# A change to a kernel

A Trainium2 kernel in raw Bass. Each change is traced through the code before it is run; then its result is given, and at the end why.

## The inputs

The reference program's inputs, by name, type and shape:

~~~text
x: float32 [16, 128, 256]
ctx_1024: float32 [16, 128, 256]
L0_attn_Q_w: float32 [16, 256, 64]
L0_attn_Q_b: float32 [16, 64]
L0_attn_K_w: float32 [16, 256, 64]
L0_attn_K_b: float32 [16, 64]
L0_attn_V_w: float32 [16, 256, 64]
L0_attn_V_b: float32 [16, 64]
L0_attn_O_w: float32 [16, 64, 256]
L0_attn_O_b: float32 [256]
L0_xattn_Wq: float32 [256, 1024]
L0_xattn_Wkv: float32 [256, 2048]
L0_xattn_Wout: float32 [1024, 256]
L0_xattn_bout: float32 [256]
L0_ffn_gate_w: float32 [8, 256]
L0_ffn_up_w: float32 [8, 256, 256]
L0_ffn_up_b: float32 [8, 256]
L0_ffn_down_w: float32 [8, 256, 256]
L0_ffn_down_b: float32 [8, 256]
L0_ffn_sh_up_w: float32 [256, 256]
L0_ffn_sh_up_b: float32 [256]
L0_ffn_sh_down_w: float32 [256, 256]
L0_ffn_sh_down_b: float32 [256]
~~~

## The kernel

This version passes the check below. Parts that the changes do not touch are left out, as marked.

~~~python
from contextlib import ExitStack
import concourse.bass as bass
from concourse import mybir
F32 = mybir.dt.float32
F32R = mybir.dt.float32r
U32 = mybir.dt.uint32
I32 = mybir.dt.int32
ALU = mybir.AluOpType
ACT = mybir.ActivationFunctionType
AX = mybir.AxisListType
P = 128
SEQS, S, D = 16, 128, 256
HEADS, DH = 16, 64
TOK = SEQS * S
KT = D // P
GROUP = 512
G = TOK // GROUP
GT = GROUP // P
QUADS = HEADS // 4
UNITS = QUADS * G
SLOTS = 2 * UNITS
SPQ = 2 * G
QW = 4 * DH
NX = 9
NE = 8
SCALE = DH ** -0.5
NEG = -1.0e30
EPS = 1e-5
ROOT_GUESS = float(0x5f3759df)
NEWTON = 3
INNER = HEADS * DH
IT = INNER // P
Q, K, V, O = range(4)
PARTS = (slice(Q, V), slice(V, O), slice(O, O + 1))
EPQ = NX // (QUADS - 1)
LAG = 2
CROSS, X2_TURN, ROUTE = 2, 5, 6
FRONT_STEPS = 46
BODY_STEPS = 55
def slices(i, n):
    return slice(i * n, (i + 1) * n)
def decoder_program(nc, x, x_t, ctx_t_in, w_quads, w_cross, w_experts, w_gate, col_bias, row_bias, down_bias,
                    out):
    st = ExitStack()
    with st:
        def sb(name, shape, dt=F32):
            return st.enter_context(nc.sbuf_tensor(name, shape, dt))
        def sem(name):
            return st.enter_context(nc.semaphore(name))
        xt_hi = sb("xt_hi", [P, KT, TOK], F32R)
        xt_lo = sb("xt_lo", [P, KT, TOK], F32R)
        xacc = sb("xacc", [P, TOK // P, D])
        w_raw = sb("w_raw", [P, 4, KT, QW])
        w_hi = sb("w_hi", [P, 4, KT, QW], F32R)
        w_lo = sb("w_lo", [P, 4, KT, QW], F32R)
# ... lines 56 to 58 left out
        ot_hi = sb("ot_hi", [P, 2, GROUP], F32R)
        ot_lo = sb("ot_lo", [P, 2, GROUP], F32R)
# ... lines 61 to 107 left out
        ctx_t = w_flat[:, 2 * GROUP:4 * GROUP].rearrange("p (k n) -> p k n", k=KT)
        x2 = qkv[:, 0:2 * GROUP].rearrange("p (t n) -> p t n", t=GT)
        x2_t = qkv[:, 4 * GROUP:6 * GROUP].rearrange("p (k n) -> p k n", k=KT)
        yacc = qkv[:, 2 * GROUP:4 * GROUP].rearrange("p (t n) -> p t n", t=GT)
        hid = [probs[:, b, :, :] for b in range(2)]
        yout = probs_t[:, :, :].rearrange("p a n -> p (a n)").rearrange("p (t n) -> p t n", t=GT)
        hid_hi = [ot_hi[:, :, :], w_hi[:, 0:2, :, :].rearrange("p a k n -> p a (k n)")]
        hid_lo = [ot_lo[:, :, :], w_lo[:, 0:2, :, :].rearrange("p a k n -> p a (k n)")]
        bank = [st.enter_context(nc.psum_tensor(f"bank{i}", [P, GROUP], F32)) for i in range(8)]
        sc_bank = bank[0:2]
        tr_bank = bank[2:4]
        pv_bank = bank[4]
        pj_bank = bank[5:7]
        up_bank = [bank[0:2], bank[2:4]]
        dn_bank = bank[4:6]
        fr_bank = bank[6:8]
# ... lines 124 to 135 left out
        ex_split = [sem("up_split"), sem("down_split")]
        proj_qk, proj_v, proj_o = sem("proj_qk"), sem("proj_v"), sem("proj_o")
        qk_ready, v_ready, o_added = sem("qk_ready"), sem("v_ready"), sem("o_added")
        scores, masked, exped = sem("scores"), sem("masked"), sem("exped")
        rsum_ready, probs_ready = sem("rsum_ready"), sem("probs_ready")
        transposed, pt_a, pt_b = sem("transposed"), sem("pt_a"), sem("pt_b")
        pv_done, ot_hi_ready, ot_ready = sem("pv_done"), sem("ot_hi_ready"), sem("ot_ready")
        dve_step = sem("dve_step")
        cross_done, cross_used = sem("cross_done"), sem("cross_used")
        x2_ready, x2_tp, x2_t_ready, x2_split = sem("x2_ready"), sem("x2_tp"), sem("x2_t_ready"), sem("x2_split")
        logit_done, shift_ready, exp_ready, comb_ready = (sem("logit_done"), sem("shift_ready"),
                                                          sem("exp_ready"), sem("comb_ready"))
        comb_tp, comb_t_ready = sem("comb_tp"), sem("comb_t_ready")
        bias_done, bias_used = sem("bias_done"), sem("bias_used")
        up_done, silu_done, hid_hi_done, hid_ready = sem("up_done"), sem("silu_done"), sem("hid_hi_done"), sem("hid_ready")
        down_done, down_used, y_ready = sem("down_done"), sem("down_used"), sem("y_ready")
        block = st.enter_context(nc.Block())
        def wait_apart(eng, semaphore, value, *more):
# ... lines 154 to 160 left out
        def v_bias(s):
            return cols[:, bass.ds(s.qo2 * 2 + (2 * IT + s.pp), 1)]
# ... lines 163 to 166 left out
        class Slot:
# ... lines 168 to 181 left out
                s.oproj = s.pp == 1 and (full or p >= 3)
                s.gn = (pl // 2 + 1) % G
                s.qn = t + (pl // 2 + 1) // G
                s.qo2 = t + (pl // 2 - 1) // G
                s.go = (pl // 2 - 1) % G
                s.qo = t + (pl // 2 - 1) // G
            def n(s, per_slot, c):
                return s.t * (SPQ * per_slot) + (s.pl * per_slot + c)
            def u(s, per_unit, c):
                return s.t * (G * per_unit) + (s.pl // 2 * per_unit + c)
        def all_slots(eng, emit, behind={}):
            for p in range(3):
                emit(Slot(0, p))
                behind.get(p, lambda: None)()
            with eng.Fori(0, QUADS - 1) as t:
                for pl in range(3, 3 + SPQ):
                    emit(Slot(t, pl))
            for pl in range(3, SPQ + 2):
                emit(Slot(QUADS - 1, pl))
                behind.get((QUADS - 1) * SPQ + pl, lambda: None)()
        @block.sync
        def _(sp):
            def load_xt(b):
                src = x_t[:, slices(b, GROUP)].rearrange("(k p) n -> p k n", p=P)
                sp.dma_start(xt_raw[b], src).then_inc(in_xt[b], 16)
            load_xt(0)
            for i, part in enumerate(PARTS):
                sp.dma_start(w_raw[:, part, :, :], w_quads[0, :, part, :, :]).then_inc(in_quad[i], 16)
                if i < 2:
                    load_xt(i + 1)
            load_xt(3)
            for b in range(G):
                if b > 0:
                    sp.wait_ge(wvo_step, b)
                sp.dma_start(ex_raw[:, :, :], w_cross[b]).then_inc(in_cross, 16)
                sp.wait_ge(xt_ready, b + 1)
                sp.dma_start(xacc[:, slices(b, GT), :], x[slices(b, GROUP), :].rearrange("(t p) d -> p t d", p=P)
                             ).then_inc(in_x[b], 16)
            sp.wait_ge(wvo_step, G)
            with sp.Fori(1, QUADS) as t:
                for i, part in enumerate(PARTS):
                    sp.wait_ge(w_split[i], t)
                    src = w_quads[bass.ds(t, 1), :, part, :, :].rearrange("o p a k n -> (o p) a k n")
                    sp.dma_start(w_raw[:, part, :, :], src).then_inc(in_raw[i], 16)
                for e3 in range(EPQ):
                    e = t * EPQ + (e3 - EPQ)
                    for i in range(2):
                        src = w_experts[i, bass.ds(e, 1), :, :].rearrange("e p n -> (e p) n")
                        sp.dma_start(ex_raw[:, i, :], src).then_inc(in_ex[i], 16)
                    wait_apart(sp, ex_split[0], e + 1, ex_split[1], e + 1)
            def load_ctx(g):
                src = ctx_t_in[:, bass.ds(g * GROUP, GROUP)].rearrange("(k p) n -> p k n", p=P)
                sp.dma_start(ctx_t, src).then_inc(in_ctx, 16)
            def store(g):
                sp.wait_ge(y_ready, g + 1)
                dst = out[bass.ds(g * GROUP, GROUP), :].rearrange("(t p) d -> p t d", p=P)
                sp.dma_start(dst, yout).then_inc(out_done, 16)
            for i in range(3):
                sp.wait_ge(w_split[i], QUADS)
            load_ctx(0)
            with sp.Fori(0, G - 1) as g:
                sp.wait_ge(cross_done, g * 2 + 2)
                load_ctx(g + 1)
                store(g)
            store(G - 1)
            sp.wait_ge(out_done, 16 * G)
        @block.gpsimd
        def _(pool):
            nc.gpsimd.memset(ident[:, :], 0.0).then_inc(pool_step, 1)
            nc.gpsimd.memset(mask[:, :], 0.0).then_inc(pool_step, 1)
            pool.wait_ge(pool_step, 2)
            nc.gpsimd.affine_select(out=ident[:, :], in_=ident[:, :], compare_op=ALU.not_equal, fill=1.0, base=0,
                                    pattern=[[-1, P]], channel_multiplier=1).then_inc(consts_ready, 1)
            nc.gpsimd.affine_select(out=mask[:, :], in_=mask[:, :], compare_op=ALU.is_ge, fill=NEG, base=0,
                                    pattern=[[-1, P]], channel_multiplier=1).then_inc(consts_ready, 1)
            nc.gpsimd.iota(iota8[:, :, :], pattern=[[0, GT], [1, NE]], base=0, channel_multiplier=0,
                           allow_small_or_imprecise_dtypes=True).then_inc(consts_ready, 1)
            pool.wait_ge(in_bcast, 16)
            for b in range(G):
                tile = xacc[:, slices(b, GT), :]
                pool.wait_ge(in_x[b], 16)
                nc.gpsimd.tensor_tensor(tile, tile, bcast[:, 0:D].unsqueeze(1).to_broadcast([P, GT, D]), ALU.add
                                        ).then_inc(x_ready, 1)
            def split(hi, lo, raw, half, done):
                nc.gpsimd.tensor_copy(hi, raw).then_inc(half, 1)
                pool.wait_ge(half, done[1])
                nc.gpsimd.tensor_tensor(lo, raw, hi.bitcast(F32), ALU.subtract).then_inc(done[0], 1)
            steps_per_quad = len(PARTS) + 2 * EPQ
            def split_part(t, i, step):
                wait_apart(pool, in_raw[i], t * 16, (proj_qk, proj_v, proj_o)[i], t * (G * (4, 2, 2)[i]))
                part = PARTS[i]
                split(w_hi[:, part, :, :], w_lo[:, part, :, :], w_raw[:, part, :, :], pool_half,
                      (w_split[i], (t - 1) * steps_per_quad + step))
            with pool.Fori(1, QUADS) as t:
                split_part(t, 0, 1)
                split_part(t, 1, 2)
                for e3 in range(EPQ):
                    for i, (hi, lo) in enumerate(((up_hi, up_lo), (down_hi, down_lo))):
                        e = t * EPQ + (e3 - EPQ)
                        wait_apart(pool, in_ex[i], e * 16 + 16)
                        split(hi[:, bass.ds(e, 1), :].rearrange("p e n -> p (e n)"),
                              lo[:, bass.ds(e, 1), :].rearrange("p e n -> p (e n)"), ex_raw[:, i, :], pool_half,
                              (ex_split[i], (t - 1) * steps_per_quad + (2 * e3 + i + 3)))
                split_part(t, 2, steps_per_quad)
            with pool.Fori(0, G) as g:
                for e in range(NX):
                    pool.wait_ge(hid_hi_done, g * NX + (e + 1))
                    nc.gpsimd.tensor_tensor(hid_lo[e % 2], hid[e % 2], hid_hi[e % 2].bitcast(F32),
                                            ALU.subtract).then_inc(hid_ready, 1)
        @block.tensor
        def _(pe):
            def project_qk(part, pair, g, o):
                for k in range(KT):
                    mm = three(pe, o, w_hi[:, part, k, slices(pair, P)], w_lo[:, part, k, slices(pair, P)],
                               xt_hi[:, k, slices(g, GROUP)], xt_lo[:, k, slices(g, GROUP)], k == 0, k == KT - 1)
                mm.then_inc(proj_qk, 1)
            def project_v(half, g, o):
# ... lines 299 to 304 left out
            def project_o(half, o):
                for j in range(2):
                    tok = slices(half * 2 + j, P)
                    for k in range(KT):
                        mm = three(pe, o[:, slices(j, D)], ot_hi[:, k, tok], ot_lo[:, k, tok],
                                   w_hi[:, O, k, :], w_lo[:, O, k, :], k == 0, k == KT - 1)
                mm.then_inc(proj_o, 1)
            pe.wait_ge(xt_ready, 1)
            pe.wait_ge(w_split[0], 1)
# ... lines 314 to 322 left out
            def cross_weights(r):
                pe.wait_ge(in_cross, 16 * (r + 1))
                for i in range(2):
                    for m in range(KT):
                        mm = pe.matmul(bank[7][:, slices(m, D)], ex_raw[:, 0, i * D + m * P:i * D + (m + 1) * P],
                                       ex_raw[:, 1, slices(i, D)], start=(r == 0 and i == 0 and m == 0),
                                       stop=(r == G - 1 and i == 1), skip_group_check=True)
                mm.then_inc(wvo_step, 1)
            def slot(s):
                def fill(f):
                    o = pj_bank[0 if s.static == SLOTS + 1 else f % 2][:, :]
                    if s.pp == 0 and s.proj:
                        if f < 2:
                            pe.wait_ge(v_ready, s.u(2, f + 1))
                            if s.static is None or s.static >= 4:
                                pe.wait_ge(o_added, s.u(2, f - 3))
                        else:
                            pe.wait_ge(qk_ready, s.u(4, 4 + f - 1))
                        if f == 0 and s.static is not None and s.gn > 0:
                            pe.wait_ge(xt_ready, s.gn + 1)
                        if f == 0 and s.gn == 0:
                            pe.wait_ge(w_split[0], s.qn + 1)
                        project_qk((Q, K)[f // 2], f % 2, s.gn, o)
                    if s.pp == 1 and f < 2 and s.proj:
                        pe.wait_ge(qk_ready, s.u(4, 4 + 3 + f))
                        if f == 0 and s.gn == 0:
                            pe.wait_ge(w_split[1], s.qn + 1)
                        project_v(f, s.gn, o)
                    if s.oproj and f >= 2:
                        if s.proj:
                            pe.wait_ge(v_ready, s.u(2, 2 + f - 1))
                        elif s.static == SLOTS + 1 and f == 3:
                            pe.wait_ge(o_added, s.u(2, -1))
                        else:
                            pe.wait_ge(o_added, s.u(2, f - 1 - 4))
                        if f == 2:
                            pe.wait_ge(ot_ready, s.u(2, 0))
                            if s.go == 0:
                                pe.wait_ge(w_split[2], s.qo + 1)
                        project_o(f - 2, o)
                def score(h):
                    if h == 0:
                        pe.wait_ge(qk_ready, s.u(4, 4))
                    if s.first > 0 or s.static is None:
                        pe.wait_ge(masked, s.n(8, -4 + 4 * h))
                    for j in range(GT):
                        rows_h = slices(h, DH)
                        mm = pe.matmul(sc_bank[h][:, slices(j, P)], qt[s.ub][rows_h, s.pp, slices(j, P)],
                                       kt[s.ub][rows_h, s.pp, slices(j, P)], start=True, stop=True)
                    mm.then_inc(scores, 1)
# ... lines 373 to 384 left out
                if s.back:
                    turn(1)
                if s.front:
                    score(1)
                fill(1)
                fill(2)
                if s.back:
                    pe.wait_ge(pt_a, s.n(1, 0))
                    pe.wait_ge(pt_b, s.n(1, 0))
                    pe.wait_ge(v_ready, s.u(2, 2 if s.pp == 1 else 0))
                    if s.static is None or s.static >= 2:
                        pe.wait_ge(ot_ready, s.n(1, -1))
                    vb = vv[s.ub if s.pp == 1 else 1 - s.ub]
# ... lines 398 to 403 left out
                fill(3)
            def cross(g, half):
                if half == 0:
                    pe.wait_ge(in_ctx, g * 16 + 16)
                    pe.wait_ge(wvo_ready, 1)
                if isinstance(g, int) and g == 0:
                    o = fr_bank[1]
                    if half == 1:
                        pe.wait_ge(cross_used, 1)
                else:
                    o = fr_bank[half]
                    pe.wait_ge(bias_used, g * 2)
                for j in range(2):
                    for k in range(KT):
                        mm = pe.matmul(o[:, slices(j, D)], ctx_t[:, k, slices(2 * half + j, P)], wvo[:, k, :],
                                       start=(k == 0), stop=(k == KT - 1))
                mm.then_inc(cross_done, 1)
            def x2_turn(g):
                pe.wait_ge(x2_ready, g + 1)
                if isinstance(g, int) and g == 0:
                    pe.wait_ge(o_added, 2 * UNITS - 2)
                for k in range(KT):
                    for j in range(GT):
                        mm = pe.transpose(fr_bank[k][:, slices(j, P)], x2[:, j, slices(k, P)], ident[:, :])
                mm.then_inc(x2_tp, 1)
            def route(g):
                pe.wait_ge(x2_t_ready, g * 2 + 2)
                for j in range(GT):
                    for k in range(KT):
                        mm = pe.matmul(fr_bank[0][:, slices(j, NE)], x2_t[:, k, slices(j, P)], gate[:, k, :],
                                       start=(k == 0), stop=(k == KT - 1))
                mm.then_inc(logit_done, 1)
            def comb_turn(g):
                pe.wait_ge(comb_ready, g + 1)
                for j in range(GT):
                    mm = pe.matmul(fr_bank[1][0:NX, slices(j, P)], comb[:, j, :], ident[:, :], start=True, stop=True)
                mm.then_inc(comb_tp, 1)
            def bias(g):
                pe.wait_ge(comb_t_ready, g + 1)
                for j in range(GT):
                    mm = pe.matmul(fr_bank[j // 2][:, slices(j % 2, D)], comb_t[:, slices(j, P)], down_b[:, :],
                                   start=True, stop=True)
                    if j % 2 == 1:
                        mm.then_inc(bias_done, 1)
            def up(g, e):
                if e == 0:
                    pe.wait_ge(x2_split, g + 1)
                if isinstance(g, int) and g == 0 and e < 2:
                    if e == 0:
                        pe.wait_ge(masked, 8 * SLOTS)
                        pe.wait_ge(pt_a, SLOTS)
                        pe.wait_ge(pt_b, SLOTS)
                        pe.wait_ge(ex_split[0], NX)
                        pe.wait_ge(ex_split[1], NX)
                else:
                    before = {0: 0, 1: -1}.get(e, e - 1)
                    pe.wait_ge(silu_done, g * (2 * NX) + 2 * before)
                for m in range(2):
                    for k in range(KT):
                        c = slice(k * D + m * P, k * D + (m + 1) * P)
                        cols_g = bass.ds(g * GROUP, GROUP)
                        mm = three(pe, up_bank[e % 2][m][:, :], up_hi[:, e, c], up_lo[:, e, c],
                                   xt_hi[:, k, cols_g], xt_lo[:, k, cols_g], k == 0, k == KT - 1)
                    mm.then_inc(up_done, 1)
            def down(g, e):
                pe.wait_ge(hid_ready, g * NX + (e + 1))
                for half in range(2):
                    if isinstance(g, int) and g == 0 and e == 0:
                        if half == 0:
                            pe.wait_ge(ot_ready, SLOTS)
                    else:
                        pe.wait_ge(down_used, g * (2 * NX) + (2 * e - 1 + half))
                    for j in (2 * half, 2 * half + 1):
                        for k in range(KT):
                            mm = three(pe, dn_bank[half][:, slices(j % 2, D)], hid_hi[e % 2][:, k, slices(j, P)],
                                       hid_lo[e % 2][:, k, slices(j, P)], down_hi[:, e, slices(k, D)],
                                       down_lo[:, e, slices(k, D)], k == 0, k == KT - 1)
                    mm.then_inc(down_done, 1)
            def ffn_and_front(g, front):
                for e in range(NX + LAG):
                    if e < NX:
                        up(g, e)
                    if e == 1:
                        comb_turn(g)
                    if e == 2:
                        bias(g)
                    if e >= LAG:
                        down(g, e - LAG)
                    if front and e == CROSS:
                        cross(g + 1, 0)
                        cross(g + 1, 1)
                    if front and e == X2_TURN:
                        x2_turn(g + 1)
                    if front and e == ROUTE:
                        route(g + 1)
            pe.wait_ge(in_small, 32)
            all_slots(pe, slot, {0: lambda: cross_weights(0), 1: lambda: cross_weights(1),
                                 2: lambda: (cross_weights(2), cross_weights(3)),
                                 27: lambda: cross(0, 0), 29: lambda: cross(0, 1), 31: lambda: x2_turn(0),
                                 32: lambda: route(0)})
            ffn_and_front(0, True)
            with pe.Fori(1, G - 1) as g:
                ffn_and_front(g, True)
            ffn_and_front(G - 1, False)
        @block.scalar
        def _(act):
            act.dma_start(cols[:, :], col_bias).then_inc(in_cols, 16)
            act.dma_start(bcast[:, :], row_bias.partition_broadcast(P)).then_inc(in_bcast, 16)
            act.dma_start(down_b[:, :], down_bias).then_inc(in_small, 16)
            act.dma_start(gate[:, :, :], w_gate).then_inc(in_small, 16)
            def split_xt(b):
                act.wait_ge(in_xt[b], 16)
                nc.scalar.activation(xt_hi[:, :, slices(b, GROUP)], xt_raw[b], ACT.Copy).then_inc(xt_hi_ready, 1)
            split_xt(0)
            def take_qk(f, g, quad, ub):
                dst = (qt, kt)[f // 2][ub][:, f % 2, :]
                b = cols[:, bass.ds(quad * 2 + ((f // 2) * IT + f % 2), 1)]
                nc.scalar.activation(dst, pj_bank[f % 2][:, :], ACT.Identity, bias=b).then_inc(qk_ready, 1)
            def take_wvo():
                act.wait_ge(wvo_step, G)
                nc.scalar.activation(wvo[:, :, :], bank[7][:, :].rearrange("p (k n) -> p k n", k=KT), ACT.Copy
                                     ).then_inc(wvo_ready, 1)
            def take_v(f, ub):
                nc.scalar.activation(vv[ub][:, 2 * f:2 * f + 2, :],
                                     pj_bank[f][:, :].rearrange("p (j n) -> p j n", j=2), ACT.Copy).then_inc(v_ready, 1)
            act.wait_ge(in_cols, 16)
            for f in range(4):
                act.wait_ge(proj_qk, f + 1)
                take_qk(f, 0, 0, 0)
            for f in range(2):
                act.wait_ge(proj_v, f + 1)
                take_v(f, 0)
            for b in range(1, G):
                split_xt(b)
            def slot(s):
                def take(f):
                    if s.pp == 0 and s.proj:
                        wait_apart(act, proj_qk, s.u(4, 4 + f + 1))
                        take_qk(f, s.gn, s.qn, 1 - s.ub)
                    if s.pp == 1 and f < 2 and s.proj:
                        act.wait_ge(proj_v, s.u(2, 2 + f + 1))
                        take_v(f, 1 - s.ub)
                def exps(h):
                    for j in range(GT):
                        act.wait_ge(masked, s.n(8, 4 * h + j + 1))
                        tile = probs[:, s.par, h, slices(j, P)]
                        nc.scalar.activation(tile, tile, ACT.Exp, scale=-1.0, bias=negmax[:, s.par, h, j:j + 1],
                                             accum_out=sums[:, s.par, h, j:j + 1]).then_inc(exped, 1)
                if s.evac_o:
                    waits = (pv_done, s.n(1, -1))
                    if s.pp == 0 and (s.static is None or s.static >= 4):
                        waits += (proj_o, s.u(2, -2))
                    wait_apart(act, *waits)
                    nc.scalar.activation(ot_hi[:, s.pp, :], pv_bank[:, :], ACT.Identity, bias=v_bias(s)
                                         ).then_inc(ot_hi_ready, 1)
                if s.front:
                    exps(0)
                take(0)
                if s.back:
                    act.wait_ge(transposed, s.n(2, 0))
                    nc.scalar.activation(probs_t[:, 1, :], tr_bank[1][:, :], ACT.Copy).then_inc(pt_b, 1)
                if s.front:
                    exps(1)
                take(1)
                take(2)
                take(3)
            def take_x2(g):
                act.wait_ge(x2_tp, g + 1)
                for k in range(KT):
                    nc.scalar.activation(x2_t[:, k, :], fr_bank[k][:, :], ACT.Copy).then_inc(x2_t_ready, 1)
            def route_exp(g):
                act.wait_ge(shift_ready, g + 1)
                nc.scalar.activation(expd[:, :, :], shifted[:, :, :], ACT.Exp).then_inc(exp_ready, 1)
            def take_comb(g):
                act.wait_ge(comb_tp, g + 1)
                nc.scalar.activation(comb_t[:, :], fr_bank[1][0:NX, :], ACT.Copy).then_inc(comb_t_ready, 1)
            def hidden(g, e):
                if not (isinstance(g, int) and g == 0 and e < 2):
                    before = {0: 0, 1: -1}.get(e, e - 1)
                    act.wait_ge(hid_ready, g * NX + before)
                for m in range(2):
                    act.wait_ge(up_done, g * (2 * NX) + (2 * e + m + 1))
                    b = 3 * IT + 2 * e + m
                    nc.scalar.activation(hid[e % 2][:, m, :], up_bank[e % 2][m][:, :], ACT.Silu,
                                         bias=cols[:, b:b + 1]).then_inc(silu_done, 1)
                if not (isinstance(g, int) and g == 0 and e < 2):
                    act.wait_ge(down_done, g * (2 * NX) + 2 * before)
                act.wait_ge(silu_done, g * (2 * NX) + (2 * e + 2))
                nc.scalar.activation(hid_hi[e % 2], hid[e % 2], ACT.Copy).then_inc(hid_hi_done, 1)
            def ffn_and_front(g, front):
                for e in range(NX):
                    hidden(g, e)
                    if e == 1:
                        take_comb(g)
                    if front and e == X2_TURN:
                        take_x2(g + 1)
                    if front and e == ROUTE:
                        route_exp(g + 1)
            all_slots(act, slot, {2: take_wvo, 31: lambda: take_x2(0),
                                  33: lambda: route_exp(0)})
            ffn_and_front(0, True)
            with act.Fori(1, G - 1) as g:
                ffn_and_front(g, True)
            ffn_and_front(G - 1, False)
        @block.vector
        def _(dve):
            nc.vector.memset(comb[:, :, :], 1.0).then_inc(dve_step, 1)
            def split_xt(b):
                dve.wait_ge(xt_hi_ready, b + 1)
                hi = xt_hi[:, :, slices(b, GROUP)]
                nc.vector.tensor_tensor(xt_lo[:, :, slices(b, GROUP)], xt_raw[b], hi.bitcast(F32),
                                        ALU.subtract).then_inc(xt_ready, 1)
            def split_part(i):
                part = PARTS[i]
                dve.wait_ge(in_quad[i], 16)
                nc.vector.tensor_copy(w_hi[:, part, :, :], w_raw[:, part, :, :]).then_inc(dve_step, 1)
                dve.wait_ge(dve_step, 2 + i)
                nc.vector.tensor_tensor(w_lo[:, part, :, :], w_raw[:, part, :, :], w_hi[:, part, :, :].bitcast(F32),
                                        ALU.subtract).then_inc(w_split[i], 1)
            split_xt(0)
            split_part(0)
# ... lines 625 to 628 left out
            split_xt(3)
            dve.wait_ge(consts_ready, 3)
            def slot(s):
                def mask_and_max(h):
                    wait_apart(dve, scores, s.n(2, h + 1))
                    for j in range(GT):
                        nc.vector.tensor_tensor_reduce(
                            probs[:, s.par, h, slices(j, P)], sc_bank[h][:, slices(j, P)], mask[:, :], -SCALE, 3.0e38,
                            ALU.add, ALU.min, negmax[:, s.par, h, j:j + 1]).then_inc(masked, 1)
                def normalise(h):
                    dve.wait_ge(exped, s.n(8, 4 * h + 4))
                    nc.vector.reciprocal(rsum[:, h, :], sums[:, s.par, h, :]).then_inc(rsum_ready, 1)
                    dve.wait_ge(rsum_ready, s.n(2, h + 1))
                    tile = probs[:, s.par, h, :].rearrange("p (j k) -> p j k", j=GT)
                    nc.vector.tensor_tensor(tile, tile, rsum[:, h, :].unsqueeze(2).to_broadcast([P, GT, P]), ALU.mult
                                            ).then_inc(probs_ready, 1)
                def add_o(half):
                    dve.wait_ge(proj_o, s.u(2, half - 1))
                    if half == 0 and s.static is None:
                        dve.wait_ge(x_ready, s.go + 1)
                    o = pj_bank[0 if s.static == SLOTS + 1 else half]
                    tile = xacc[:, s.go * GT + 2 * half:s.go * GT + 2 * half + 2, :]
                    nc.vector.tensor_tensor(tile, o[:, :].rearrange("p (j n) -> p j n", j=2), tile,
                                            ALU.add).then_inc(o_added, 1)
                if s.evac_o:
                    dve.wait_ge(ot_hi_ready, s.n(1, -1))
                    nc.vector.scalar_tensor_tensor(out=ot_lo[:, s.pp, :], in0=pv_bank[:, :], scalar=v_bias(s),
                                                   in1=ot_hi[:, s.pp, :].bitcast(F32), op0=ALU.add,
                                                   op1=ALU.subtract).then_inc(ot_ready, 1)
                if s.front:
                    mask_and_max(0)
                if s.back:
                    dve.wait_ge(transposed, s.n(2, -1))
                    nc.vector.tensor_copy(probs_t[:, 0, :], tr_bank[0][:, :]).then_inc(pt_a, 1)
                if s.front:
                    normalise(0)
                    mask_and_max(1)
                if s.oproj:
                    add_o(0)
                if s.front:
                    normalise(1)
                if s.oproj:
                    add_o(1)
            class Chain:
                per_body = BODY_STEPS
                c, g = 1 + len(PARTS), 0
                def step(s, ins, wait=lambda eng, semaphore, value: eng.wait_ge(semaphore, value)):
                    s.c += 1
                    ins.then_inc(dve_step, 1)
                    wait(dve, dve_step, s.g * s.per_body + s.c)
            ch = Chain()
            def statistics(src, st6, m, r):
                for j in range(GT):
                    last = nc.vector.bn_stats(st6[:, j, :], src(j))
                ch.step(last, wait_apart)
                for j in range(GT):
                    last = nc.vector.bn_aggr(m[:, j, :], st6[:, j, :])
                ch.step(last, wait_apart)
                ch.step(nc.vector.tensor_scalar(var_eps[:, :], m[:, :, 1], EPS, None, ALU.add))
                ch.step(nc.vector.tensor_scalar(r[:, :].bitcast(I32), var_eps[:, :].bitcast(I32), -0.5, ROOT_GUESS,
                                                ALU.mult, ALU.add))
                for _ in range(NEWTON):
                    ch.step(nc.vector.tensor_tensor(root_sq[:, :], r[:, :], r[:, :], ALU.mult))
                    ch.step(nc.vector.scalar_tensor_tensor(out=root_sq[:, :], in0=root_sq[:, :], scalar=-0.5,
                                                           in1=var_eps[:, :], op0=ALU.mult, op1=ALU.mult))
                    ch.step(nc.vector.scalar_tensor_tensor(out=r[:, :], in0=root_sq[:, :], scalar=1.5,
                                                           in1=r[:, :], op0=ALU.add, op1=ALU.mult))
            def apply(src, dst, m, r):
                for j in range(GT):
                    last = nc.vector.tensor_scalar(dst[:, j, :], src(j), m[:, j, 0:1], r[:, j:j + 1],
                                                   ALU.subtract, ALU.mult)
                return last
            def tile_of(g):
                def src(j):
                    return xacc[:, bass.ds(g * GT + j, 1), :].rearrange("p t n -> p (t n)")
                return src
            def norm1_stats(g):
                if isinstance(g, int) and g == 0:
                    dve.wait_ge(o_added, 2 * (UNITS - G + 1))
                statistics(tile_of(g), stats, mv, rstd)
            def norm1(g):
                ch.step(apply(tile_of(g), x1, mv, rstd))
                ch.step(nc.vector.tensor_tensor(x1, x1, bcast[:, D:2 * D].unsqueeze(1).to_broadcast([P, GT, D]),
                                                ALU.add))
            def add_cross(g, half):
                dve.wait_ge(cross_done, g * 2 + (half + 1))
                tile = x1[:, 2 * half:2 * half + 2, :]
                o = fr_bank[1 if isinstance(g, int) and g == 0 else half]
                nc.vector.tensor_tensor(tile, o[:, :].rearrange("p (j n) -> p j n", j=2), tile, ALU.add
                                        ).then_inc(cross_used, 1)
            def norm2_stats(g):
                dve.wait_ge(cross_used, g * 2 + 2)
                statistics(lambda j: x1[:, j, :], stats, mv, rstd)
            def norm2(g):
                apply(lambda j: x1[:, j, :], x2, mv, rstd).then_inc(x2_ready, 1)
            def split_x2(g):
                dve.wait_ge(x2_t_ready, g * 2 + 2)
                cols_g = bass.ds(g * GROUP, GROUP)
                ch.step(nc.vector.tensor_copy(xt_hi[:, :, cols_g], x2_t))
                nc.vector.tensor_tensor(xt_lo[:, :, cols_g], x2_t, xt_hi[:, :, cols_g].bitcast(F32), ALU.subtract
                                        ).then_inc(x2_split, 1)
            def best_two(g):
                dve.wait_ge(logit_done, g + 1)
                ch.step(nc.vector.tensor_copy(logits[:, :, :],
                                              fr_bank[0][:, 0:GT * NE].rearrange("p (j e) -> p j e", j=GT)),
                        wait_apart)
                for j in range(GT):
                    last = nc.vector.max(top8[:, j, :], logits[:, j, :])
                ch.step(last)
                top = top8[:, :, 0:1]
                nc.vector.tensor_tensor(shifted[:, :, 0:NE], logits[:, :, :], top.to_broadcast([P, GT, NE]), ALU.subtract)
                nc.vector.tensor_tensor(shifted[:, :, NE:NE + 2], top8[:, :, 0:2], top.to_broadcast([P, GT, 2]),
                                        ALU.subtract).then_inc(shift_ready, 1)
                for j in range(GT):
                    last = nc.vector.max_index(idx8[:, j, :], top8[:, j, :], logits[:, j, :])
                ch.step(last)
                ch.step(nc.vector.tensor_copy(idx2[:, :, :], idx8[:, :, 0:2]))
                for i in range(2):
                    last = nc.vector.tensor_tensor(hot[:, i, :, :], iota8[:, :, :],
                                                   idx2[:, :, i:i + 1].to_broadcast([P, GT, NE]), ALU.is_equal)
                ch.step(last)
            def weigh(g):
                dve.wait_ge(exp_ready, g + 1)
                ch.step(nc.vector.tensor_reduce(zsum[:, :], expd[:, :, 0:NE], AX.X, ALU.add))
                ch.step(nc.vector.reciprocal(rz[:, :], zsum[:, :]))
                ch.step(nc.vector.tensor_tensor(best[:, :, :], expd[:, :, NE:NE + 2],
                                                rz[:, :].unsqueeze(2).to_broadcast([P, GT, 2]), ALU.mult))
                ch.step(nc.vector.tensor_reduce(bsum[:, :], best[:, :, :], AX.X, ALU.add))
                ch.step(nc.vector.tensor_scalar(bsum[:, :], bsum[:, :], 1e-20, None, ALU.add))
                ch.step(nc.vector.reciprocal(rb[:, :], bsum[:, :]))
                ch.step(nc.vector.tensor_tensor(wbest[:, :, :], best[:, :, :],
                                                rb[:, :].unsqueeze(2).to_broadcast([P, GT, 2]), ALU.mult))
                for i in range(2):
                    last = nc.vector.tensor_tensor(hot[:, i, :, :], hot[:, i, :, :],
                                                   wbest[:, :, i:i + 1].to_broadcast([P, GT, NE]), ALU.mult)
                ch.step(last)
                nc.vector.tensor_tensor(comb[:, :, 0:NE], hot[:, 0, :, :], hot[:, 1, :, :], ALU.add
                                        ).then_inc(comb_ready, 1)
            def start_y(g):
                dve.wait_ge(comb_ready, g + 1)
                nc.vector.tensor_copy(comb_f[:, :, :], comb[:, :, :])
                if not (isinstance(g, int) and g == 0):
                    dve.wait_ge(y_ready, g)
                for half in range(2):
                    dve.wait_ge(bias_done, g * 2 + (half + 1))
                    nc.vector.tensor_tensor(yacc[:, 2 * half:2 * half + 2, :],
                                            fr_bank[half][:, :].rearrange("p (j n) -> p j n", j=2),
                                            x2[:, 2 * half:2 * half + 2, :], ALU.add).then_inc(bias_used, 1)
                dve.wait_ge(bias_used, g * 2 + 2)
            def add_expert(g, e):
                for half in range(2):
                    dve.wait_ge(down_done, g * (2 * NX) + (2 * e + half + 1))
                    if e > 0:
                        dve.wait_ge(down_used, g * (2 * NX) + (2 * e - 1 + half))
                    for j in (2 * half, 2 * half + 1):
                        last = nc.vector.scalar_tensor_tensor(
# ... lines 785 to 787 left out
            def finish(g):
                dve.wait_ge(down_used, g * (2 * NX) + 2 * NX)
                statistics(lambda j: yacc[:, j, :], stats3, mv3, rstd3)
                if not (isinstance(g, int) and g == 0):
                    dve.wait_ge(out_done, g * 16)
                apply(lambda j: yacc[:, j, :], yout, mv3, rstd3).then_inc(y_ready, 1)
            def ffn_and_front(g, front):
                ch.g, ch.c = g, FRONT_STEPS
                if front:
                    norm1_stats(g + 1)
                start_y(g)
                if front:
                    norm1(g + 1)
                for e in range(LAG, NX + LAG):
                    add_expert(g, e - LAG)
                    if front and e == CROSS:
                        add_cross(g + 1, 0)
                        add_cross(g + 1, 1)
                        norm2_stats(g + 1)
                    if front and e == CROSS + 1:
                        norm2(g + 1)
                    if front and e == X2_TURN:
                        split_x2(g + 1)
                    if front and e == ROUTE:
                        best_two(g + 1)
                    if front and e == ROUTE + 1:
                        weigh(g + 1)
                finish(g)
                if front:
                    ch.c - FRONT_STEPS == BODY_STEPS or fail(ch.c - FRONT_STEPS)
            def fail(n):
                raise ValueError(f"{n} steps of VectorE per group")
            all_slots(dve, slot, {27: lambda: norm1_stats(0), 28: lambda: (norm1(0), add_cross(0, 0)),
                                  30: lambda: (add_cross(0, 1), norm2_stats(0)), 31: lambda: norm2(0), 32: lambda: split_x2(0),
                                  33: lambda: (best_two(0), weigh(0))})
            dve.wait_ge(o_added, 2 * UNITS)
            ch.c == FRONT_STEPS or fail(ch.c)
            ffn_and_front(0, True)
            with dve.Fori(1, G - 1) as g:
                ffn_and_front(g, True)
            ffn_and_front(G - 1, False)
def kernel(**inputs):
# ... lines 830 to 833 left out
    def heads_in(w):
        return w.reshape(QUADS, 4, KT, P, DH).transpose(0, 3, 2, 1, 4).reshape(QUADS, P, KT, QW)
# ... lines 836 to 839 left out
    up = np.concatenate([a["L0_ffn_up_w"], a["L0_ffn_sh_up_w"][None]])
    down = np.concatenate([a["L0_ffn_down_w"], a["L0_ffn_sh_down_w"][None]])
    up_b = np.concatenate([a["L0_ffn_up_b"], a["L0_ffn_sh_up_b"][None]])
    def by_partition(w):
        return w.reshape(NX, KT, P, D).transpose(0, 2, 1, 3).reshape(NX, P, KT * D)
# ... lines 845 to 861 left out
    aps = {k: nc.dram_tensor(f"in_{k}", v.shape, F32, kind="ExternalInput").ap() for k, v in arrays.items()}
    out = nc.dram_tensor("out_0", (TOK, D), F32, kind="ExternalOutput").ap()
# ... lines 864 to 867 left out
~~~

## The check

Each version is built for the chip and then run in the instruction-level simulator with its race detector on. The run must end, and the outputs must be finite and agree with the reference within bounds. A version can fail by a data race, a semaphore race, a deadlock, NaN or inf, wrong values, a read of memory that it has not written, or a refusal by the build. The simulator fills memory that was never written with NaN and refuses most reads of bytes that still belong to an earlier tile.

## Change 1, to the kernel above

~~~diff
--- before.py
+++ after.py
@@ -35,8 +35,8 @@
 EPQ = NX // (QUADS - 1)
 LAG = 2
 CROSS, X2_TURN, ROUTE = 2, 5, 6
-FRONT_STEPS = 46
-BODY_STEPS = 55
+FRONT_STEPS = 45
+BODY_STEPS = 54
 def slices(i, n):
     return slice(i * n, (i + 1) * n)
 def decoder_program(nc, x, x_t, ctx_t_in, w_quads, w_cross, w_experts, w_gate, col_bias, row_bias, down_bias,
@@ -111,8 +111,8 @@
         yacc = qkv[:, 2 * GROUP:4 * GROUP].rearrange("p (t n) -> p t n", t=GT)
         hid = [probs[:, b, :, :] for b in range(2)]
         yout = probs_t[:, :, :].rearrange("p a n -> p (a n)").rearrange("p (t n) -> p t n", t=GT)
-        hid_hi = [ot_hi[:, :, :], w_hi[:, 0:2, :, :].rearrange("p a k n -> p a (k n)")]
-        hid_lo = [ot_lo[:, :, :], w_lo[:, 0:2, :, :].rearrange("p a k n -> p a (k n)")]
+        hid_hi = [w_hi[:, 0:2, :, :].rearrange("p a k n -> p a (k n)"), ot_hi[:, :, :]]
+        hid_lo = [w_lo[:, 0:2, :, :].rearrange("p a k n -> p a (k n)"), ot_lo[:, :, :]]
         bank = [st.enter_context(nc.psum_tensor(f"bank{i}", [P, GROUP], F32)) for i in range(8)]
         sc_bank = bank[0:2]
         tr_bank = bank[2:4]
@@ -143,6 +143,7 @@
         dve_step = sem("dve_step")
         cross_done, cross_used = sem("cross_done"), sem("cross_used")
         x2_ready, x2_tp, x2_t_ready, x2_split = sem("x2_ready"), sem("x2_tp"), sem("x2_t_ready"), sem("x2_split")
+        x2_hi_ready = sem("x2_hi_ready")
         logit_done, shift_ready, exp_ready, comb_ready = (sem("logit_done"), sem("shift_ready"),
                                                           sem("exp_ready"), sem("comb_ready"))
         comb_tp, comb_t_ready = sem("comb_tp"), sem("comb_t_ready")
@@ -185,6 +186,7 @@
                 s.qo2 = t + (pl // 2 - 1) // G
                 s.go = (pl // 2 - 1) % G
                 s.qo = t + (pl // 2 - 1) // G
+                s.one_bank = s.static is not None and s.static >= SLOTS - 1
             def n(s, per_slot, c):
                 return s.t * (SPQ * per_slot) + (s.pl * per_slot + c)
             def u(s, per_unit, c):
@@ -283,11 +285,25 @@
                               lo[:, bass.ds(e, 1), :].rearrange("p e n -> p (e n)"), ex_raw[:, i, :], pool_half,
                               (ex_split[i], (t - 1) * steps_per_quad + (2 * e3 + i + 3)))
                 split_part(t, 2, steps_per_quad)
-            with pool.Fori(0, G) as g:
+            def x2_lo(g):
+                cols_g = bass.ds(g * GROUP, GROUP)
+                for k in range(KT):
+                    pool.wait_ge(x2_hi_ready, g * 2 + (k + 1))
+                    pool.wait_ge(x2_t_ready, g * 2 + (k + 1))
+                    nc.gpsimd.tensor_tensor(xt_lo[:, k, cols_g], x2_t[:, k, :], xt_hi[:, k, cols_g].bitcast(F32),
+                                            ALU.subtract).then_inc(x2_split, 1)
+            def hidden_lo(g, front):
                 for e in range(NX):
                     pool.wait_ge(hid_hi_done, g * NX + (e + 1))
                     nc.gpsimd.tensor_tensor(hid_lo[e % 2], hid[e % 2], hid_hi[e % 2].bitcast(F32),
                                             ALU.subtract).then_inc(hid_ready, 1)
+                    if front and e == X2_TURN:
+                        x2_lo(g + 1)
+            x2_lo(0)
+            hidden_lo(0, True)
+            with pool.Fori(1, G - 1) as g:
+                hidden_lo(g, True)
+            hidden_lo(G - 1, False)
         @block.tensor
         def _(pe):
             def project_qk(part, pair, g, o):
@@ -330,7 +346,7 @@
                 mm.then_inc(wvo_step, 1)
             def slot(s):
                 def fill(f):
-                    o = pj_bank[0 if s.static == SLOTS + 1 else f % 2][:, :]
+                    o = pj_bank[0 if s.one_bank else f % 2][:, :]
                     if s.pp == 0 and s.proj:
                         if f < 2:
                             pe.wait_ge(v_ready, s.u(2, f + 1))
@@ -351,8 +367,8 @@
                     if s.oproj and f >= 2:
                         if s.proj:
                             pe.wait_ge(v_ready, s.u(2, 2 + f - 1))
-                        elif s.static == SLOTS + 1 and f == 3:
-                            pe.wait_ge(o_added, s.u(2, -1))
+                        elif s.one_bank and (f == 3 or s.static == SLOTS + 1):
+                            pe.wait_ge(o_added, s.u(2, f - 4))
                         else:
                             pe.wait_ge(o_added, s.u(2, f - 1 - 4))
                         if f == 2:
@@ -388,6 +404,9 @@
                     score(1)
                 fill(1)
                 fill(2)
+                if s.static == SLOTS:
+                    route(0)
+                    up(0, 0)
                 if s.back:
                     pe.wait_ge(pt_a, s.n(1, 0))
                     pe.wait_ge(pt_b, s.n(1, 0))
@@ -421,13 +440,14 @@
             def x2_turn(g):
                 pe.wait_ge(x2_ready, g + 1)
                 if isinstance(g, int) and g == 0:
-                    pe.wait_ge(o_added, 2 * UNITS - 2)
+                    pe.wait_ge(o_added, 2 * UNITS - 4)
                 for k in range(KT):
                     for j in range(GT):
                         mm = pe.transpose(fr_bank[k][:, slices(j, P)], x2[:, j, slices(k, P)], ident[:, :])
                 mm.then_inc(x2_tp, 1)
             def route(g):
                 pe.wait_ge(x2_t_ready, g * 2 + 2)
+                pe.wait_ge(x2_hi_ready, g * 2 + 2)
                 for j in range(GT):
                     for k in range(KT):
                         mm = pe.matmul(fr_bank[0][:, slices(j, NE)], x2_t[:, k, slices(j, P)], gate[:, k, :],
@@ -447,14 +467,15 @@
                         mm.then_inc(bias_done, 1)
             def up(g, e):
                 if e == 0:
-                    pe.wait_ge(x2_split, g + 1)
+                    pe.wait_ge(x2_split, g * 2 + 2)
                 if isinstance(g, int) and g == 0 and e < 2:
                     if e == 0:
                         pe.wait_ge(masked, 8 * SLOTS)
+                        pe.wait_ge(ex_split[0], NX)
+                        pe.wait_ge(ex_split[1], NX)
+                    else:
                         pe.wait_ge(pt_a, SLOTS)
                         pe.wait_ge(pt_b, SLOTS)
-                        pe.wait_ge(ex_split[0], NX)
-                        pe.wait_ge(ex_split[1], NX)
                 else:
                     before = {0: 0, 1: -1}.get(e, e - 1)
                     pe.wait_ge(silu_done, g * (2 * NX) + 2 * before)
@@ -479,9 +500,9 @@
                                        hid_lo[e % 2][:, k, slices(j, P)], down_hi[:, e, slices(k, D)],
                                        down_lo[:, e, slices(k, D)], k == 0, k == KT - 1)
                     mm.then_inc(down_done, 1)
-            def ffn_and_front(g, front):
+            def ffn_and_front(g, front, started=0):
                 for e in range(NX + LAG):
-                    if e < NX:
+                    if started <= e < NX:
                         up(g, e)
                     if e == 1:
                         comb_turn(g)
@@ -499,9 +520,9 @@
             pe.wait_ge(in_small, 32)
             all_slots(pe, slot, {0: lambda: cross_weights(0), 1: lambda: cross_weights(1),
                                  2: lambda: (cross_weights(2), cross_weights(3)),
-                                 27: lambda: cross(0, 0), 29: lambda: cross(0, 1), 31: lambda: x2_turn(0),
-                                 32: lambda: route(0)})
-            ffn_and_front(0, True)
+                                 27: lambda: cross(0, 0), 28: lambda: cross(0, 1), 30: lambda: x2_turn(0),
+                                 32: lambda: up(0, 1)})
+            ffn_and_front(0, True, started=2)
             with pe.Fori(1, G - 1) as g:
                 ffn_and_front(g, True)
             ffn_and_front(G - 1, False)
@@ -570,6 +591,8 @@
             def take_x2(g):
                 act.wait_ge(x2_tp, g + 1)
                 for k in range(KT):
+                    nc.scalar.activation(xt_hi[:, k, bass.ds(g * GROUP, GROUP)], fr_bank[k][:, :], ACT.Copy
+                                         ).then_inc(x2_hi_ready, 1)
                     nc.scalar.activation(x2_t[:, k, :], fr_bank[k][:, :], ACT.Copy).then_inc(x2_t_ready, 1)
             def route_exp(g):
                 act.wait_ge(shift_ready, g + 1)
@@ -588,10 +611,12 @@
                                          bias=cols[:, b:b + 1]).then_inc(silu_done, 1)
                 if not (isinstance(g, int) and g == 0 and e < 2):
                     act.wait_ge(down_done, g * (2 * NX) + 2 * before)
+                elif e == 1:
+                    act.wait_ge(proj_o, 2 * UNITS)
                 act.wait_ge(silu_done, g * (2 * NX) + (2 * e + 2))
                 nc.scalar.activation(hid_hi[e % 2], hid[e % 2], ACT.Copy).then_inc(hid_hi_done, 1)
-            def ffn_and_front(g, front):
-                for e in range(NX):
+            def ffn_and_front(g, front, started=0):
+                for e in range(started, NX):
                     hidden(g, e)
                     if e == 1:
                         take_comb(g)
@@ -599,9 +624,9 @@
                         take_x2(g + 1)
                     if front and e == ROUTE:
                         route_exp(g + 1)
-            all_slots(act, slot, {2: take_wvo, 31: lambda: take_x2(0),
-                                  33: lambda: route_exp(0)})
-            ffn_and_front(0, True)
+            all_slots(act, slot, {2: take_wvo, 30: lambda: take_x2(0),
+                                  32: lambda: (route_exp(0), hidden(0, 0))})
+            ffn_and_front(0, True, started=1)
             with act.Fori(1, G - 1) as g:
                 ffn_and_front(g, True)
             ffn_and_front(G - 1, False)
@@ -646,7 +671,7 @@
                     dve.wait_ge(proj_o, s.u(2, half - 1))
                     if half == 0 and s.static is None:
                         dve.wait_ge(x_ready, s.go + 1)
-                    o = pj_bank[0 if s.static == SLOTS + 1 else half]
+                    o = pj_bank[0 if s.one_bank else half]
                     tile = xacc[:, s.go * GT + 2 * half:s.go * GT + 2 * half + 2, :]
                     nc.vector.tensor_tensor(tile, o[:, :].rearrange("p (j n) -> p j n", j=2), tile,
                                             ALU.add).then_inc(o_added, 1)
@@ -721,12 +746,6 @@
                 statistics(lambda j: x1[:, j, :], stats, mv, rstd)
             def norm2(g):
                 apply(lambda j: x1[:, j, :], x2, mv, rstd).then_inc(x2_ready, 1)
-            def split_x2(g):
-                dve.wait_ge(x2_t_ready, g * 2 + 2)
-                cols_g = bass.ds(g * GROUP, GROUP)
-                ch.step(nc.vector.tensor_copy(xt_hi[:, :, cols_g], x2_t))
-                nc.vector.tensor_tensor(xt_lo[:, :, cols_g], x2_t, xt_hi[:, :, cols_g].bitcast(F32), ALU.subtract
-                                        ).then_inc(x2_split, 1)
             def best_two(g):
                 dve.wait_ge(logit_done, g + 1)
                 ch.step(nc.vector.tensor_copy(logits[:, :, :],
@@ -806,8 +825,6 @@
                         norm2_stats(g + 1)
                     if front and e == CROSS + 1:
                         norm2(g + 1)
-                    if front and e == X2_TURN:
-                        split_x2(g + 1)
                     if front and e == ROUTE:
                         best_two(g + 1)
                     if front and e == ROUTE + 1:
@@ -818,8 +835,8 @@
             def fail(n):
                 raise ValueError(f"{n} steps of VectorE per group")
             all_slots(dve, slot, {27: lambda: norm1_stats(0), 28: lambda: (norm1(0), add_cross(0, 0)),
-                                  30: lambda: (add_cross(0, 1), norm2_stats(0)), 31: lambda: norm2(0), 32: lambda: split_x2(0),
-                                  33: lambda: (best_two(0), weigh(0))})
+                                  29: lambda: (add_cross(0, 1), norm2_stats(0), norm2(0)),
+                                  32: lambda: (best_two(0), weigh(0))})
             dve.wait_ge(o_added, 2 * UNITS)
             ch.c == FRONT_STEPS or fail(ch.c)
             ffn_and_front(0, True)
~~~

### Trace

1. The hunks, in order.
 - FRONT_STEPS goes 46 to 45 and BODY_STEPS 55 to 54.
 - `hid_hi` and `hid_lo` swap: index 0 lies on w_hi/w_lo[:, 0:2], index 1 on ot_hi/ot_lo.
 - New semaphore `x2_hi_ready`, and `one_bank` for slots 31 to 33.
 - Pool: `x2_lo` writes xt_lo, and the expert loop is peeled.
 - PE: `fill` uses one bank from slot 31; `route(0)` and `up(0, 0)` go inside slot 32; the waits of `x2_turn`, `route` and `up` change; `started` is added; cross(0,1), x2_turn(0) and up(0,1) sit behind slots 28, 30 and 32.
 - ACT: `take_x2` also writes xt_hi; `hidden(0, 0)` moves behind slot 32; hidden(0,1) waits on proj_o.
 - DVE: add_o uses `one_bank`; split_x2 is removed; norm2 moves behind 29, and best_two and weigh move from 33 to 32.

2. Do the counts agree? `split_x2` held one `ch.step`, so each front and each body loses one: 45 and 54. Its wait on x2_t_ready belonged to its own reads. `best_two` still waits on logit_done.

3. Are slots 31 and 33 safe on bank 5? UNITS is 16 and SLOTS is 32. Slot 31 projects unit 14. With f=2 it waits o_added >= 30-3 = 27, the bank-5 half of unit 13. With f=3 it waits u(2, -1) = 29, the first half of unit 14. Slot 33 waits 30 and then 31. `add_o` picks the same bank, so each reuse inside the slots follows its read.

4. Does bank 6 become free in time for x2_turn(0)? Its last projection use is the second half of unit 13, whose add raises o_added to 28, and the new wait is 2*16-4 = 28. Bank 7 held cross(0,*), and x2_ready comes after add_cross(0,1) on DVE. Both banks close.

5. Are the x2 aliases free so early? The layout of qkv is partly left out. DVE writes x2 after slot 29, where it has waited for both score increments of that slot. ACT writes x2_t only after x2_tp, which PE raises after the slot-30 PV matmuls; the Trainium skill's TensorE page states that matmuls complete in program order. Nothing printed shows a fault.

6. Does the new split get its inputs? ACT writes xt_hi from PSUM, raising x2_hi_ready, then x2_t, raising x2_t_ready. Pool waits for both at g*2+k+1 and reads SBUF only, so it never touches PSUM. `up` waits x2_split >= g*2+2, matching two increments per group. `route` waits for both ACT counts at g*2+2 before overwriting fr_bank[0]. In a middle trip, g=1, the thresholds are 3 and 4. For the last front, g+1=3, they are 7 and 8. The next x2_t write follows an x2_tp that PE raises after up(g,0) saw x2_split, so Pool's old read is over.

7. Could slot 32 deadlock? PE stops for x2_t_ready=2, x2_split=2 and masked=256. Slot 31's scores and x2_turn(0) are already issued, and none of these producers needs the PV of slot 32. DVE best_two follows slot 32 and needs the route already issued. ACT route_exp then feeds weigh. No cycle appears. In later groups Pool's x2_lo(g+1) follows hid_lo 5, while x2_turn(g+1) needs norm2 after add_expert(1), so this order also progresses.

8. Do up(0,0) and up(0,1) enter free banks? Banks 0 and 1 follow masked=256, the last score read. Banks 2 and 3 follow pt_a and pt_b at 32. Both are covered.

9. Does hidden(0,0) overwrite live data? hid[0] aliases probs[:, 0]. Its Silu waits for up_done, and up(0,0) stands after the slot-32 `turn(1)` on PE. hid_hi[0] covers Q and K weights last read at slot 28. hid_hi[1] is ot_hi, and `act.wait_ge(proj_o, 2 * UNITS)` waits for all 32 half-projections before overwriting it. Pool's write of ot_lo follows through hid_hi_done. These aliases hold.

10. What frees banks 4 and 5 for down(0,0)? `dn_bank = bank[4:6]`. Half 0 waits ot_ready >= 32, which covers pv_bank's evacuation. Half 1 at g=0, e=0 enters the `if` and executes no wait. It writes bank 5 with a starting matmul.

11. Who last reads bank 5? Slot 33's `add_o(1)` on DVE, through `pj_bank[0 if s.one_bank else half]`, raises o_added to 32. PE's largest o_added threshold is 31, in slot 33 with f=3. That covers `add_o(0)` only.

12. Does a later wait supply the missing edge? In the old order, weigh(0) ran behind slot 33, after add_o(1) on DVE. PE's `comb_turn(0)` waits comb_ready >= 1 and precedes down(0,0), so it carried the ordering. Now weigh(0) runs behind slot 32, before slot 33's adds. comb_ready=1 can be reached while add_o(1) has not started.

13. The remaining PE waits between project_o(1) and down(0,0), half 1:
 - `up(0, 2)` needs silu_done >= 2, from hidden(0,0), before ACT's slot 33.
 - `bias(0)` needs comb_t_ready >= 1. ACT's take_comb follows hidden(0,1), which waits proj_o=32. That says PE wrote bank 5, not that DVE read it.
 - hid_ready >= 1 comes from Pool for expert 0.
 - ot_ready=32 comes from DVE in slot 33, but ahead of `add_o`.
 - The bias_used waits of cross(1,*) stand after down(0,0).
 DVE's own `wait_ge(o_added, 2 * UNITS)` does not hold PE. No edge leads from the last bank-5 read to the PE write.

14. Is this an actual conflict? project_o(1) raises proj_o to 32, which releases add_o(1) on DVE; PE meanwhile moves on through comb_turn, up(0,2) and bias to bank 5. Both touch all 128 partitions of one bank. The Trainium skill's PSUM page requires a semaphore guard per bank and quadrant between a TensorE write and a VectorE read. The usual delay between them is not such a guard.

15. Forecast: the counts, aliases and split handshakes close, and no deadlock appears. The unordered pair on bank 5, DVE slot-33 `add_o(1)` against PE `down(0, 0)` half 1, exists in every schedule as a missing edge, though the bytes may often still come out right. A race detector should report it first, as a data race. The left-out PE lines of `slot` and `turn` come before slot 33's final project_o, so they cannot order a later DVE read.

Verdict before the run: it fails with a data race (chance of passing: 9 in 100).

### Result

The version failed with a data race.

~~~text
PsumBankConflict: PSUM bank conflict (core 0): PE WRITE(bank5) and the earlier DVE READ(bank5) both use PSUM bank 5, partitions 0-31, and nothing orders them: the earlier instruction is DVE instruction #820 and engine PE is only synchronized with DVE instructions through #819.
Prior Instruction I-4939 : DVE TensorTensor wait:S[proj_o]>=32 out=[dt.float32@xacc_set+3584:[[4096, 128], [1, 512]]] in=[dt.float32@bank5_set:[[512, 128], [1, 512]], dt.float32@xacc_set+3584:[[4096, 128], [1, 512]]] op=AluOpType.add  update:S[o_added]++1
Current Instruction I-1923 :  PE Matmult out=[dt.float32@bank5_set:[[512, 128], [1, 256]]] in=[dt.float32r@down_hi_set:[[4608, 128], [1, 256]], dt.float32r@w_hi_set+256:[[2048, 128], [1, 128]]] start_tensor_calc=True stop_tensor_calc=False tile_size=(128, 128) tile_position=(0, 0) 
~~~

## Trying a fix

Steps 10 to 14 found this fault: the message pairs slot 33's DVE read of bank5, I-4939 waiting for proj_o>=32, with the PE write I-1923 in down(0, 0). PE needs DVE's 32nd o_added before half 1; the first use of bank 5 there lacks it.

~~~diff
--- before.py
+++ after.py
@@ -493,4 +493,6 @@
                         if half == 0:
                             pe.wait_ge(ot_ready, SLOTS)
+                        else:
+                            pe.wait_ge(o_added, 2 * UNITS)
                     else:
                         pe.wait_ge(down_used, g * (2 * NX) + (2 * e - 1 + half))
~~~

The last add_o(1) raises o_added to 32 on completing its read of bank 5, so half 1 starts after it. That add needs only work already issued on PE: proj_o=32, and the routing before it needs no down result, so no deadlock should follow. No step count changes. The remaining risk is a later race hidden so far, such as one on the left-out qkv layout or in the peeled groups; the printed handshakes there close. Chance of passing: 88 in 100.

The patched version passed the check.

The run confirms that one wait, at `g == 0, e == 0`, half 1, ends the reported conflict and brings no deadlock; the patched version was not run on a chip. The patch cures the fault and keeps the whole change. It gives up only the overlap of slot 33's `add_o(1)` with half 1 of `down(0, 0)`, which share a bank. Moving `weigh(0)` back behind slot 33 would also order them, but would undo a part of the change.

## Why change 1 failed

The rule that decides the case is on the Trainium skill's PSUM page: two engines on one bank and quadrant must be ordered by a semaphore. Half 1 was just as bare before the change; `weigh(0)` behind slot 33 made `comb_ready`, which `comb_turn(0)` awaits, cover `add_o(1)`. On a chip an overlap would raise PSUM_COLLISION, by the same page; the copies and matmuls in between make one improbable, but nothing guarantees that.

The trace in hindsight. Steps 10 to 13 decided it and hold: half 1 has no wait, PE's largest `o_added` threshold is 31, and `weigh(0)` had carried the old edge.

Recounted: 27 and 29 for slot 31, 30 and 31 for slot 33, 28 for `x2_turn`, 7 and 8 for the last front. Step 6 misplaces one count: 3 and 4 belong to `x2_lo(1)`, which is called in the peeled trip g=0; the loop trip g=1 calls `x2_lo(2)`, whose thresholds are 5 and 6. The handshake closes all the same.

Step 5 rested on the left-out qkv layout. Steps 7 and 9 touched partly left-out `slot` and `turn` lines. The patched version's pass settles these for the simulator only.

To carry over. When work that raises a semaphore is moved earlier on its engine, list which older reads and writes on that engine the semaphore was also covering, and check that each buffer or PSUM bank that another engine uses after waiting on it still has an edge from them.
